# A change to a kernel

A Trainium2 kernel in raw Bass. Each change is traced through the code before it is run; then its result is given, and at the end why.

## The inputs

The reference program's inputs, by name, type and shape:

~~~text
L0_attn_x: float32 [8, 256, 128]
L0_attn_wq: float32 [1024, 128]
L0_attn_w_kv_down: float32 [64, 128]
L0_attn_w_k_up: float32 [1024, 64]
L0_attn_w_v_up: float32 [1024, 64]
L0_attn_wo: float32 [128, 1024]
L0_ffn_gate_w: float32 [128, 8]
L0_ffn_gate_b: float32 [8]
L0_ffn_w1: float32 [8, 128, 512]
L0_ffn_b1: float32 [8, 512]
L0_ffn_w2: float32 [8, 512, 128]
L0_ffn_b2: float32 [8, 128]
~~~

## The kernel

This version passes the check below. Parts that the changes do not touch are left out, as marked.

~~~python
from contextlib import ExitStack
import numpy as np
import concourse.bass as bass
from concourse import mybir
F32 = mybir.dt.float32
F32R = mybir.dt.float32r
BF16 = mybir.dt.bfloat16
I32 = mybir.dt.int32
U32 = mybir.dt.uint32
ALU = mybir.AluOpType
ACT = mybir.ActivationFunctionType
X_AXIS = mybir.AxisListType.X
P = 128
B, S, C = 8, 256, 128
NT = B * S // P
TPB = S // P
H, HD = 16, 64
HALF = HD // 2
LAT = 64
NG = 4
HPG = H // NG
NP = H // 2
NI = 2 * NG
E, FF = 8, 512
FB = FF // P
TOP_K = 2
NR = NT + E - 2
B1W = E * FF // P
BW = B1W + E * C // P
LN_EPS = 1e-5
NEG = -1e30
SW = P + S
def host_constants():
    f = np.float32
    inv = (f(1.0) / f(10000.0) ** (np.arange(0, HD, 2, dtype=f) / f(HD))).astype(f)
    ang = np.arange(S, dtype=f)[None, :] * np.tile(inv, HPG)[:, None]
# ... lines 37 to 49 left out
def wait(eng, s, v):
    if not isinstance(v, int) or v > 0:
        eng.wait_ge(s, v)
def build(nc, x, wqT, w_downT, w_kupT, w_vup, woT, gate_w, gate_b, w1, b1, w2, b2,
          c_rot, c_ident, c_mask, c_before, c_expert, c_excl, c_incl, c_tile, out):
    with ExitStack() as ctx:
        def sb(name, shape, dt=F32):
            return ctx.enter_context(nc.sbuf_tensor(name, shape, dt))
        def sem(name):
            return ctx.enter_context(nc.semaphore(name))
        bank = [ctx.enter_context(nc.psum_tensor(f"bank{i}", [P, 512], F32)) for i in range(8)]
        s_bank, t_bank, j_bank, o_bank, y_bank = bank[0:2], bank[2:4], bank[4:6], bank[6], bank[7]
        sorted_x = nc.dram_tensor("sorted_x", [NR * P, C], F32).ap()
        sorted_g = nc.dram_tensor("sorted_g", [NR * P, C], F32).ap()
# ... lines 64 to 78 left out
        ones16 = sb("ones16", [P, P], BF16)
        pos = sb("pos", [P, NT], U32)
# ... lines 81 to 100 left out
        def start_tensors():
            with ExitStack() as ph:
                t = {}
                for name, shape, dt in (
# ... lines 105 to 107 left out
                        ("gw", [C, E], F32), ("gw_h", [C, E], F32R), ("gw_l", [C, E], F32R), ("gb", [P, E], F32),
                        ("cex", [P, NT, E], F32), ("cexcl", [P, E, E], F32), ("cincl", [P, E, E], F32),
                        ("ctile", [1, NR, E], F32), ("cbef", [P, P], F32), ("cbef16", [P, P], BF16),
                        ("halfneg", [P, NT], F32), ("zeros", [P, C], F32),
                        ("st6", [P, NT, 6], F32), ("mv", [P, NT, 2], F32), ("veps", [P, NT], F32),
                        ("rstd", [P, NT], F32), ("lg", [P, NT, E], F32), ("top", [P, NT, E], F32),
                        ("topi", [P, NT, E], U32), ("topf", [P, NT, 2], F32), ("estar", [P, NT], F32),
                        ("hot", [P, NT, E], F32), ("hot16", [P, NT, E], BF16), ("cnt_i", [P, E], I32),
                        ("tiles_i", [P, E], I32), ("tiles_f", [P, E], F32), ("prod", [P, 2, E, E], F32),
                        ("excl", [P, E], F32), ("incl", [P, E], F32), ("base", [P, E], F32),
                        ("rank", [P, NT, E], F32), ("rank2", [P, NT, E], F32), ("posf", [P, NT], F32),
                        ("cmp", [1, NR, E], F32), ("tef", [1, NR], F32),
                        ("bias_in", [P, BW], F32), ("bias_rest", [P, 2, BW], F32), ("bias_parts", [P, 3, BW], BF16)):
                    t[name] = ph.enter_context(nc.sbuf_tensor(name, shape, dt))
                return t
        T = start_tensors()
        T["wq_in"] = w1_sb[:, 0:H * HD]
        T["wkup"] = w1_sb[:, H * HD:2 * H * HD]
        T["lgT"] = w1_sb[0:E, 2 * H * HD:2 * H * HD + NT * P]
        xsT = sb("xsT", [P, 2, P])
        hid = sb("hid", [P, 2, FF])
        hidT = sb("hidT", [P, 2, FB, P])
        xs = sb("xs", [P, 2, C])
        z = sb("z", [P, NR, C])
        NC_IN = 6
        x_in = [sem(f"x_in{q}") for q in range(4)]
# ... lines 134 to 159 left out
        latT_done = sem("latT_done")
        latT_high = sem("latT_high")
        latT_low = sem("latT_low")
        lat_turned = sem("lat_turned")
        lat_copied = sem("lat_copied")
        hot_ready = sem("hot_ready")
        cnt_done = sem("cnt_done")
        pos_ready = sem("pos_ready")
        tile_ready = sem("tile_ready")
        bias_step = sem("bias_step")
        bias_split = sem("bias_split")
        scattered = sem("scattered")
        proj_done = sem("proj_done")
        rope_done = sem("rope_done")
        staged_ready = sem("staged_ready")
        qk_in = [sem(f"qk_in{i}") for i in range(NG)]
        scores_done = sem("scores_done")
        masked_ready = sem("masked_ready")
        exp_done = sem("exp_done")
        rden_ready = sem("rden_ready")
        probs_ready = sem("probs_ready")
        probsT_done = sem("probsT_done")
        probsT_high = sem("probsT_high")
# ... lines 183 to 205 left out
        def program(eng, start, body, finish, experts):
            start()
            body(0, False)
            finish(0)
            experts()
            body(1, False)
            with eng.Fori(2, B - 1) as b:
                body(b, False)
            body(B - 1, True)
            finish(B - 1)
        def over_tiles(eng, step):
            step(-1, 1)
            step(0, 0)
# ... lines 219 to 224 left out
        def has(t, lead):
            return not isinstance(t, int) or 0 <= t + lead < NR
        def at(b, *which):
            return isinstance(b, int) and b in which
        def after(b, h):
            return (b, h + 1) if h + 1 < H else (b + 1, 0)
        def by_pool(b):
            return not at(b, 0, 1)
        block = ctx.enter_context(nc.Block())
        @block.sync
        def _(sp):
            def place(b, g):
# ... lines 237 to 239 left out
                for hh in range(HPG):
                    for half in range(2):
                        to = HD * (hh % 2) + HALF * half
                        sp.dma_start(qk_sb[to:to + HALF, :, 2 * g + hh // 2, :],
                                     staged[HALF * hh:HALF * (hh + 1), g % 2, half]).then_inc(qk_in[g], 16)
            def start():
                sp.sem_inc(out_done, 16)
                xv = x.rearrange("b (n p) c -> p (b n) c", p=P)
                def rows_in(q):
                    n = slice(q * NT // 4, (q + 1) * NT // 4)
                    sp.dma_start(x_sb[:, n, :], xv[:, n, :]).then_inc(x_in[q], 16)
                rows_in(0)
                sp.dma_start(T["wdnT"][:], w_downT).then_inc(wd_in, 16)
                sp.dma_start(T["gw"][:], gate_w).then_inc(wd_in, 16)
                sp.dma_start(ident[:], c_ident).then_inc(id_in, 16)
                sp.dma_start(T["wq_in"][:], wqT).then_inc(wq_in, 16)
                sp.dma_start(T["wkup"][:], w_kupT).then_inc(wk_in, 16)
                rows_in(1)
                sp.dma_start(rot[:], c_rot).then_inc(m_in, 16)
                sp.dma_start(T["wv_sb"][:], w_vup).then_inc(w_in, 16)
                sp.dma_start(T["wo_sb"][:], woT).then_inc(w_in, 16)
                for q in range(2, 4):
                    rows_in(q)
                for dst, src in (("cex", c_expert), ("cexcl", c_excl), ("cincl", c_incl),
                                 ("cbef", c_before), ("ctile", c_tile[0:1]),
                                 ("gb", gate_b.rearrange("(a e) -> a e", a=1).broadcast_to([P, E]))):
                    sp.dma_start(T[dst][:], src).then_inc(c_in, 16)
                sp.dma_start(mask[:, 0:P], c_mask).then_inc(m_in, 16)
                sp.dma_start(mask[:, 2 * P:3 * P], c_mask).then_inc(m_in, 16)
                sp.dma_start(T["bias_in"][:, 0:B1W], b1.rearrange("e (q f) -> (e q) f", f=B1W)).then_inc(fb_in, 16)
                sp.dma_start(T["bias_in"][:, B1W:BW], b2.rearrange("e (q f) -> (e q) f", f=BW - B1W)).then_inc(fb_in, 16)
                sp.wait_ge(zero_ready, 1)
                sp.dma_start(sorted_x.rearrange("(j p) c -> p j c", p=P),
                             T["zeros"][:].unsqueeze(1).broadcast_to([P, NR, C])).then_inc(zero_out, 16)
                for g in range(NG):
                    place(0, g)
                sp.wait_ge(wsplit_low, 4)
                sp.wait_ge(lg_done, 1)
                sp.dma_start(w1_sb[:].rearrange("p (e f) -> p e f", e=E), w1.rearrange("e c f -> c e f")).then_inc(f_in, 16)
                for k in range(FB):
                    sp.dma_start(w2_sb[:, k], w2.rearrange("e (k p) c -> k p e c", p=P)[k]).then_inc(f_in, 16)
                sp.wait_ge(bias_split, 1)
                for i in range(3):
                    sp.dma_start(b1_sb[i:i + 1, :].rearrange("a (p f) -> a p f", f=B1W),
                                 T["bias_parts"][:, i, 0:B1W]).then_inc(fb_spread, 16)
                    sp.dma_start(b2_sb[i:i + 1, :].rearrange("a (p f) -> a p f", p=P),
                                 T["bias_parts"][:, i, B1W:BW]).then_inc(fb_spread, 16)
            def store(b):
                ov = out.rearrange("b (n p) c -> b p n c", p=P)[bass.ds(b, 1)].rearrange("a p n c -> (a p) n c")
                sp.dma_start(ov, res[:]).then_inc(out_done, 16)
            def body(b, last):
                if not at(b, 0):
                    place(b, NG - 1)
                if not at(b, 0, 1):
                    sp.wait_ge(res_ready, b - 1)
                    sp.sem_inc(store_turn, 1)
                    store(b - 1)
                if not last:
                    for g in range(NG - 1):
                        place(b + 1, g)
                else:
                    sp.wait_ge(res_ready, B - 1)
                    store(0)
            def finish(b):
                if b == B - 1:
                    sp.wait_ge(res_ready, B)
                    store(b)
            def experts():
                sp.wait_ge(scattered, 16 * NT)
                def load(t, i):
                    wait(sp, xsT_done, t - 1)
                    sp.dma_start(xs[:, i, :], sorted_x[bass.ds(t * P, P), :]).then_inc(xs_in[i], 16)
                load(0, 0)
                load(1, 1)
                with sp.Fori(1, NR // 2) as m:
                    for i in range(2):
                        load(2 * m + i, i)
                for q in range(2):
                    n = slice(q * NR // 2, (q + 1) * NR // 2)
                    sp.wait_ge(g_ready, q + 1)
                    sp.dma_start(sorted_g.rearrange("(j p) c -> p j c", p=P)[:, n, :], z[:, n, :]).then_inc(g_out, 16)
# ... lines 321 to 323 left out
        def _(pool):
            def rotated(b, n):
                pool.wait_ge(rope_done, NI * b + n + 1)
                g = n // 2
                if g >= 2:
                    pool.wait_ge(qk_in[g - 2], 128 * b + 128)
                else:
                    wait(pool, qk_in[g + 2], 128 * b)
                pool.tensor_tensor(staged[:, g % 2, :, n % 2, :], rot_out[:, n % 2, :, 0:S], rot_out[:, n % 2, :, S:2 * S],
                                   op=ALU.add).then_inc(staged_ready, 1)
            def scale(b, h):
                pool.wait_ge(rden_ready, H * b + h + 1)
                wait(pool, probsT_done, H * b + h - 1)
                pool.sem_inc(scale_turn, 1)
                for i, c in enumerate(rows):
                    m = pool.tensor_scalar(probs[:, h % 2, c], pexp[:, h % 4, c], rden[:, h % 4, i:i + 1], 1.0,
                                           ALU.mult, ALU.mult)
                m.then_inc(probs_ready, 1)
            def split_biases():
                parts, rest = T["bias_parts"], T["bias_rest"]
                pool.wait_ge(fb_in, 32)
                pool.tensor_copy(parts[:, 0, :], T["bias_in"][:]).then_inc(bias_step, 1)
                pool.wait_ge(bias_step, 1)
                pool.tensor_tensor(rest[:, 0, :], T["bias_in"][:], parts[:, 0, :], op=ALU.subtract).then_inc(bias_step, 1)
                pool.wait_ge(bias_step, 2)
                pool.tensor_copy(parts[:, 1, :], rest[:, 0, :]).then_inc(bias_step, 1)
                pool.wait_ge(bias_step, 3)
                pool.tensor_tensor(rest[:, 1, :], rest[:, 0, :], parts[:, 1, :], op=ALU.subtract).then_inc(bias_step, 1)
                pool.wait_ge(bias_step, 4)
                pool.tensor_copy(parts[:, 2, :], rest[:, 1, :]).then_inc(bias_split, 1)
            def scatter(n):
                if n == 0:
                    pool.wait_ge(zero_out, 16)
                    pool.wait_ge(pos_ready, 1)
                pool.indirect_dma_start(
                    out=sorted_x, out_offset=bass.IndirectOffsetOnAxis(ap=pos[:, n:n + 1], axis=0),
                    in_=xn[:, n, :], in_offset=None).then_inc(scattered, 16)
            def gather(n):
                if n == 0:
                    pool.wait_ge(scattered, 16 * NT)
                    pool.wait_ge(g_out, 32)
                pool.indirect_dma_start(
                    out=gate[:, n, :], out_offset=None, in_=sorted_g,
                    in_offset=bass.IndirectOffsetOnAxis(ap=pos[:, n:n + 1], axis=0)).then_inc(g_in, 16)
            def start():
                pool.memset(T["zeros"][:], 0.0).then_inc(zero_ready, 1)
                pool.memset(mask[:, P:2 * P], 0.0)
                pool.memset(lat[:].bitcast(F32), 0.0)
                pool.memset(T["halfneg"][:], -0.5).then_inc(zero_ready, 1)
                pool.wait_ge(zero_ready, 2)
                def rstd(q):
                    n = slice(q * NT // 4, (q + 1) * NT // 4)
                    pool.wait_ge(var_ready, q + 1)
                    pool.tensor_tensor(T["rstd"][:, n], T["veps"][:, n], T["halfneg"][:, n],
                                       op=ALU.pow).then_inc(rstd_ready, 1)
                rstd(0)
                rstd(1)
                for n in range(NI):
                    if n in (2, 4):
                        rstd(n // 2 + 1)
                    rotated(0, n)
                split_biases()
            def body(b, last):
                for h in range(H):
                    if not (last and h == H - 1) and by_pool(after(b, h)[0]):
                        scale(*after(b, h))
                    if h == 1 and not at(b, 0):
                        rotated(b, NI - 1)
                    if h % 2 and h > 1 and not last:
                        rotated(b + 1, (h - 3) // 2)
                    if at(b, 0, 1) and h >= 4:
                        for n in ((2 * h - 8, 2 * h - 7) if h < 8 else (h,)):
                            (scatter, gather)[b](n)
            program(pool, start, body, lambda b: None, lambda: None)
        @block.vector
        def _(dve):
            step = [0]
            def then(ins):
                step[0] += 1
                ins.then_inc(dve_step, 1)
                dve.wait_ge(dve_step, step[0])
            def rotate(b, n, r):
                if r == 0:
                    dve.wait_ge(proj_done, NI * b + n + 1)
                    wait(dve, staged_ready, NI * b + n - 1)
                m = dve.tensor_tensor(rot_out[:, n % 2, r, :], j_bank[n % 2][:], rot[:, r, :], op=ALU.mult)
                if r == 1:
                    m.then_inc(rope_done, 1)
            def row_max(b, h):
                for i, c in enumerate(rows):
                    t = dve.tensor_tensor_reduce(masked[:, h % 2, c], s_bank[h % 2][:, c], mask[:, c], -1.0, -NEG * 1e8,
                                                 ALU.add, ALU.min, negmax[:, h % 2, i:i + 1])
                t.then_inc(masked_ready, 1)
            def denominators(b, h, ahead=True):
                dve.wait_ge(exp_done, H * b + h + 1)
                if ahead:
                    dve.wait_ge(scores_done, H * b + h + 3)
                dve.reciprocal(rden[:, h % 4, :], rowsum[:, h % 4, :]).then_inc(rden_ready, 1)
            def probs_low(b, h):
                dve.wait_ge(probsT_high, H * b + h + 1)
                dve.tensor_tensor(probsT[:, h % 2, 1, :], t_bank[h % 2][:, 0:SW], probsT[:, h % 2, 0, :].bitcast(F32),
                                  op=ALU.subtract).then_inc(probsT_ready, 1)
            def stats(q):
                dve.wait_ge(x_in[q], 16)
                n4 = range(q * NT // 4, (q + 1) * NT // 4)
                for n in n4:
                    last = dve.bn_stats(T["st6"][:, n, :], x_sb[:, n, :])
                then(last)
                for n in n4:
                    last = dve.bn_aggr(T["mv"][:, n, :], T["st6"][:, n, :])
                then(last)
                n = slice(q * NT // 4, (q + 1) * NT // 4)
                dve.tensor_scalar(T["veps"][:, n], T["mv"][:, n, 1], LN_EPS, None, ALU.add).then_inc(var_ready, 1)
            def normalise(q):
                dve.wait_ge(rstd_ready, q + 1)
                for n in range(q * NT // 4, (q + 1) * NT // 4):
                    dve.tensor_scalar(xn[:, n, :], x_sb[:, n, :], T["mv"][:, n, 0:1], T["rstd"][:, n:n + 1],
                                      ALU.subtract, ALU.mult).then_inc(xn_ready, 1)
            def turned_low(q):
                dve.wait_ge(xT_high, q + 1)
                c = slice(q * 512, (q + 1) * 512)
                dve.tensor_tensor(xnT_l[:, c], bank[q][:], xnT_h[:, c].bitcast(F32), op=ALU.subtract).then_inc(xT_low, 1)
            def route_top():
                hot, top, topi = T["hot"], T["top"], T["topi"]
                dve.wait_ge(lg_done, 1)
                then(dve.tensor_tensor(T["lg"][:], y_bank[:, 0:NT * E].rearrange("p (n e) -> p n e", e=E),
                                       T["gb"][:].unsqueeze(1).broadcast_to([P, NT, E]), op=ALU.add))
                for n in range(NT):
                    last = dve.max(top[:, n, :], T["lg"][:, n, :])
                then(last)
            def route_index():
                hot, top, topi = T["hot"], T["top"], T["topi"]
                for n in range(NT):
                    last = dve.max_index(topi[:, n, :], top[:, n, :], T["lg"][:, n, :])
                then(last)
                then(dve.tensor_copy(T["topf"][:], topi[:, :, 0:2]))
                then(dve.tensor_reduce(T["estar"][:], T["topf"][:], X_AXIS, ALU.max))
                then(dve.tensor_tensor(hot[:], T["cex"][:], T["estar"][:].unsqueeze(2).broadcast_to([P, NT, E]),
                                       op=ALU.is_equal))
                dve.tensor_copy(T["hot16"][:], hot[:]).then_inc(hot_ready, 1)
            def route_place():
                dve.wait_ge(cnt_done, 1)
                then(dve.tensor_scalar(T["cnt_i"][:], y_bank[:, 256:256 + E], float(P - 1), None, ALU.add))
                then(dve.tensor_scalar(T["tiles_i"][:], T["cnt_i"][:], 7, None, ALU.arith_shift_right))
                then(dve.tensor_copy(T["tiles_f"][:], T["tiles_i"][:]))
                tb = T["tiles_f"][:].unsqueeze(1).broadcast_to([P, E, E])
                prod, base, rank = T["prod"], T["base"], T["rank"]
                dve.tensor_tensor(prod[:, 0], T["cexcl"][:], tb, op=ALU.mult)
                then(dve.tensor_tensor(prod[:, 1], T["cincl"][:], tb, op=ALU.mult))
                dve.tensor_reduce(T["excl"][:], prod[:, 0], X_AXIS, ALU.add)
                then(dve.tensor_reduce(T["incl"][:], prod[:, 1], X_AXIS, ALU.add))
                then(dve.tensor_scalar(base[:], T["excl"][:], float(P), None, ALU.mult))
                then(dve.tensor_tensor(rank[:], y_bank[:, 0:NT * E].rearrange("p (n e) -> p n e", e=E),
                                       base[:].unsqueeze(1).broadcast_to([P, NT, E]), op=ALU.add))
                then(dve.tensor_tensor(T["rank2"][:], rank[:], T["hot"][:], op=ALU.mult))
                then(dve.tensor_reduce(T["posf"][:], T["rank2"][:], X_AXIS, ALU.add))
                dve.tensor_copy(pos[:], T["posf"][:]).then_inc(pos_ready, 1)
                then(dve.tensor_tensor(T["cmp"][:], T["incl"][0:1, :].unsqueeze(1).broadcast_to([1, NR, E]),
                                       T["ctile"][:], op=ALU.is_le))
                then(dve.tensor_reduce(T["tef"][:], T["cmp"][:], X_AXIS, ALU.add))
                dve.tensor_scalar(tile_e[:], T["tef"][:], float(E - 1), None, ALU.min).then_inc(tile_ready, 1)
            def start():
                def weight_low(n, lo, hi, whole, k):
                    dve.wait_ge(wsplit_high, n + 1)
                    dve.scalar_tensor_tensor(out=lo, in0=whole, scalar=k, in1=hi.bitcast(F32), op0=ALU.mult,
                                             op1=ALU.subtract).then_inc(wsplit_low, 1)
                def latents_low(q):
                    dve.wait_ge(latT_high, q + 1)
                    c = slice(q * 512, (q + 1) * 512)
                    dve.tensor_tensor(latT[LAT:P, c], bank[6][LAT:P, :], latT[LAT:P, c].bitcast(F32),
                                      op=ALU.subtract).then_inc(latT_low, 1)
                dve.memset(ones16[:], 1.0).then_inc(hot_ready, 1)
                stats(0)
                normalise(0)
                weight_low(0, T["wdnT_l"][:], T["wdnT_h"][:], T["wdnT"][:], 1.0)
                weight_low(1, T["gw_l"][:], T["gw_h"][:], T["gw"][:], 1.0)
                turned_low(0)
                weight_low(2, wq_l[:], wq_h[:], T["wq_in"][:], HD ** -0.5)
                weight_low(3, wk_l[:], wk_h[:], T["wkup"][:], 1.0)
                latents_low(0)
                stats(1)
                dve.wait_ge(m_in, 48)
                for n in range(NI):
                    rotate(0, n, 0)
                    rotate(0, n, 1)
                    q = n // 2
                    if n in (0, 2, 4):
                        normalise(q + 1)
                    if n in (1, 3):
                        stats(q + 2)
                    if n in (2, 4, 6):
                        turned_low(q)
                    if n == 7:
                        dve.wait_ge(zero_ready, 2)
                        for h in range(2):
                            dve.wait_ge(scores_done, h + 1)
                            row_max(0, h)
                    if n in (3, 5, 7):
                        latents_low(q)
                dve.wait_ge(scores_done, 3)
                dve.wait_ge(exp_done, 1)
                row_max(0, 2)
                dve.wait_ge(c_in, 16 * NC_IN)
                dve.tensor_copy(T["cbef16"][:], T["cbef"][:]).then_inc(hot_ready, 1)
                denominators(0, 0, ahead=False)
            def latents(b):
                if at(b, 0):
                    dve.wait_ge(lat_copied, 1)
                wait(dve, pv_done, H * b)
                dve.tensor_copy(lat[:, :, :, LAT:2 * LAT], lat_all[:, bass.ds(2 * b, 2), :, :].bitcast(F32)
                                .rearrange("p n s l -> p s n l")).then_inc(lat_ready, 1)
            def gate_product(b):
                dve.wait_ge(y_done, b + 1)
                dve.wait_ge(g_in, 16 * NT)
                dve.wait_ge(out_done, 16 * b)
                dve.tensor_tensor(gated[:].rearrange("p n c -> p (n c)"), y_bank[:, 0:2 * C],
                                  gate[:, bass.ds(2 * b, 2), :].rearrange("p n c -> p (n c)"),
                                  op=ALU.mult).then_inc(y_read, 1)
            def residual(b):
                dve.wait_ge(y_read, b + 1)
                dve.tensor_tensor(res[:], gated[:], x_sb[:, bass.ds(2 * b, 2), :], op=ALU.add).then_inc(res_ready, 1)
            def body(b, last):
                for h in range(H):
                    if not (last and h == H - 1):
                        denominators(*after(b, h), ahead=(h + 3 < H or not last))
                    if h + 3 < H:
                        row_max(b, h + 3)
                    elif not last:
                        row_max(b + 1, h + 3 - H)
                    probs_low(b, h)
                    if h == 0:
                        latents(b)
                        if not at(b, 0, 1):
                            rotate(b, NI - 1, 1)
                    elif not last:
                        if h % 2:
                            rotate(b + 1, h // 2, 0)
                        else:
                            rotate(b + 1, h // 2 - 1, 1)
                    if h == 2 and not at(b, 0, 1):
                        gate_product(b - 1)
                    if h == 3 and not at(b, 0, 1):
                        residual(b - 1)
                    if at(b, 0) and h in (0, 1, 3):
                        (route_top, route_index, None, route_place)[h]()
                    if last and h == 8:
                        dve.wait_ge(out_done, 16 * (B - 1))
                        then(dve.tensor_tensor(y_keep[:], y_keep[:], gate[:, 0:2, :], op=ALU.mult))
                        dve.tensor_tensor(res[:], y_keep[:], x_sb[:, 0:2, :], op=ALU.add).then_inc(res_ready, 1)
            def finish(b):
                if b == 0:
                    rotate(1, NI - 1, 1)
                    dve.wait_ge(y_done, 1)
                    dve.tensor_copy(y_keep[:].rearrange("p n c -> p (n c)"), y_bank[:, 0:2 * C]).then_inc(y_read, 1)
                else:
                    dve.wait_ge(out_done, 16 * B)
                    gate_product(b)
                    residual(b)
            def experts():
                def step(t, i):
                    o = 1 - i
                    if has(t, 2):
                        dve.wait_ge(xsT_done, t + 3)
                        wait(dve, h_done, t + 1)
                        dve.tensor_copy(xsT[:, i, :], bank[i][:, 0:P]).then_inc(xsT_ready, 1)
                    if has(t, 0):
                        dve.wait_ge(hidT_done, t + 1)
                        wait(dve, e_done, t - 1)
                        dve.tensor_copy(hidT[:, i].rearrange("p k n -> p (k n)"), t_bank[i][:]).then_inc(hidT_ready, 1)
                    if has(t, -1):
                        dve.wait_ge(e_done, t)
                        dve.tensor_scalar(z[:, bass.ds(t - 1, 1), :].rearrange("p a c -> p (a c)"), bank[6 + o][:, 0:C],
                                          float(TOP_K), None, ALU.mult).then_inc(z_ready, 1)
                dve.wait_ge(xsT_done, 1)
                dve.tensor_copy(xsT[:, 0, :], bank[0][:, 0:P]).then_inc(xsT_ready, 1)
                over_tiles(dve, step)
            program(dve, start, body, finish, experts)
        @block.scalar
        def _(act):
            def exponentials(b, h):
                act.wait_ge(masked_ready, H * b + h + 1)
                wait(act, probs_ready, H * b + h - 3)
                for i, c in enumerate(rows):
                    e = act.activation(pexp[:, h % 4, c], masked[:, h % 2, c], ACT.Exp, bias=negmax[:, h % 2, i:i + 1],
                                       scale=-1.0, accum_out=rowsum[:, h % 4, i:i + 1])
                e.then_inc(exp_done, 1)
            def scale(b, h):
                act.wait_ge(rden_ready, H * b + h + 1)
                wait(act, probsT_done, H * b + h - 1)
                for i, c in enumerate(rows):
                    m = act.mul(probs[:, h % 2, c], pexp[:, h % 4, c], rden[:, h % 4, i:i + 1])
                m.then_inc(probs_ready, 1)
            def probs_high(b, h):
                act.wait_ge(probsT_done, H * b + h + 1)
                wait(act, pv_done, H * b + h - 1)
                act.copy(probsT[:, h % 2, 0, :], t_bank[h % 2][:, 0:SW]).then_inc(probsT_high, 1)
            def ctx_out(b, p):
                act.wait_ge(pv_done, H * b + 2 * p + 2)
                if p == 0:
                    wait(act, y_done, b)
                act.copy(ctxT[:, p, :], o_bank[:, 0:S]).then_inc(ctx_ready, 1)
            def start():
                act.wait_ge(wd_in, 32)
                act.copy(T["wdnT_h"][:], T["wdnT"][:]).then_inc(wsplit_high, 1)
                act.copy(T["gw_h"][:], T["gw"][:]).then_inc(wsplit_high, 1)
                def latents_copied(q):
                    act.wait_ge(lat_turned, q + 1)
                    act.copy(lat_all[:, q * NT // 4:(q + 1) * NT // 4].rearrange("p n s l -> p (n s l)"),
                             bank[7][:]).then_inc(lat_copied, 1)
                for q in range(4):
                    c = slice(q * 512, (q + 1) * 512)
                    act.wait_ge(xT_done, q + 1)
                    act.copy(xnT_h[:, c], bank[q][:]).then_inc(xT_high, 1)
                    if q == 3:
                        exponentials(0, 0)
                    if q == 0:
                        act.wait_ge(wq_in, 16)
                        act.mul(wq_h[:], T["wq_in"][:], HD ** -0.5).then_inc(wsplit_high, 1)
                    if q == 1:
                        act.wait_ge(vo_done, 1)
                        for i in range(2):
                            act.copy(vo_sb[:, 4 * i:4 * i + 4, :].rearrange("p n c -> p (n c)"), bank[2 + i][:]).then_inc(vo_ready, 1)
                    act.wait_ge(latT_done, q + 1)
                    act.copy(latT[:, c], bank[6][:]).then_inc(latT_high, 1)
                    if q == 0:
                        act.wait_ge(wk_in, 16)
                        act.copy(wk_h[:], T["wkup"][:]).then_inc(wsplit_high, 1)
                    act.wait_ge(lgT_done, q + 1)
                    act.copy(T["lgT"][:, c], bank[q][0:E, :]).then_inc(lgT_ready, 1)
                    if q > 0:
                        latents_copied(q - 1)
                latents_copied(3)
                exponentials(0, 1)
                scale(0, 0)
            def body(b, last):
                for h in range(H):
                    if h + 2 < H:
                        exponentials(b, h + 2)
                    elif not last:
                        exponentials(b + 1, h + 2 - H)
                    if not by_pool(after(b, h)[0]):
                        scale(*after(b, h))
                    probs_high(b, h)
                    if h == 0 and not at(b, 0, 1):
                        ctx_out(b - 1, NP - 1)
                    if h % 2 == 0 and h > 0:
                        ctx_out(b, h // 2 - 1)
            def finish(b):
                ctx_out(b, NP - 1)
            def experts():
                def step(t, i):
                    if has(t, 1):
                        act.wait_ge(h_done, t + 2)
                        wait(act, hidT_done, t)
                        act.activation(hid[:, 1 - i, :], j_bank[1 - i][:], ACT.Gelu).then_inc(hid_ready, 1)
                over_tiles(act, step)
                for q in range(2):
                    n = slice(q * NR // 2, (q + 1) * NR // 2)
                    act.wait_ge(z_ready, (q + 1) * NR // 2)
                    act.activation(z[:, n, :], z[:, n, :], ACT.Silu).then_inc(g_ready, 1)
            program(act, start, body, finish, experts)
        @block.tensor
        def _(pe):
            def split_matmul(o, lhs, rhs, start=True, stop=True):
                (lh, ll), (rh, rl) = lhs, rhs
                pe.matmul(o, lh, rh, start=start, stop=False)
                pe.matmul(o, lh, rl, start=False, stop=False)
                return pe.matmul(o, ll, rh, start=False, stop=stop)
            def project(b, n):
                g = n // 2
                wait(pe, rope_done, NI * b + n - 1)
                for half in range(2):
                    c = slice((2 * g + half) * P, (2 * g + half + 1) * P)
                    o, t = j_bank[n % 2][:, half * S:(half + 1) * S], bass.ds(b * S, S)
                    if n % 2 == 0:
                        m = split_matmul(o, (wq_h[:, c], wq_l[:, c]), (xnT_h[:, t], xnT_l[:, t]))
                    else:
                        pe.matmul(o, wk_h[:, c], latT[:, t], start=True, stop=False)
                        m = pe.matmul(o, wk_l[:, c], latT[:, t], start=False, stop=True)
                m.then_inc(proj_done, 1)
            def scores(b, h):
# ... lines 705 to 711 left out
            def turn(b, h):
                pe.wait_ge(probs_ready, H * b + h + 1)
                wait(pe, probsT_ready, H * b + h - 1)
                for k in range(3):
                    t = pe.transpose(t_bank[h % 2][:, k * P:(k + 1) * P], probs[:, h % 2, k * P:(k + 1) * P], ident[:])
                t.then_inc(probsT_done, 1)
            def values(b, h):
                if h == 0:
                    pe.wait_ge(lat_ready, b + 1)
                if h % 2 == 0:
                    wait(pe, ctx_ready, NP * b + h // 2)
                pe.wait_ge(probsT_ready, H * b + h + 1)
                c = slice(LAT, 3 * LAT) if h % 2 == 0 else slice(0, 2 * LAT)
                split_matmul(o_bank[:, 0:S], [lat[:, k, 0, c] for k in range(2)],
                             [probsT[:, h % 2, k, 0:S] for k in range(2)], start=(h % 2 == 0), stop=False)
                split_matmul(o_bank[:, P:S], [lat[:, k, 1, c] for k in range(2)],
                             [probsT[:, h % 2, k, S:SW] for k in range(2)], start=False,
                             stop=(h % 2 == 1)).then_inc(pv_done, 1)
            def output(b, p):
                if p == 0:
                    wait(pe, y_read, b)
                pe.wait_ge(ctx_ready, NP * b + p + 1)
                for i in range(2):
                    m = pe.matmul(y_bank[:, i * C:(i + 1) * C], ctxT[:, p, i * P:(i + 1) * P], vo_sb[:, p, :],
                                  start=(p == 0 and i == 0), stop=(p == NP - 1), skip_group_check=True)
                if p == NP - 1:
                    m.then_inc(y_done, 1)
            def turn_rows(q):
                for n in range(q * NT // 4, (q + 1) * NT // 4):
                    pe.wait_ge(xn_ready, n + 1)
                    t = pe.transpose(bank[q][:, (n % 4) * P:(n % 4 + 1) * P], xn[:, n, :], ident[:])
                t.then_inc(xT_done, 1)
            def count_tokens():
                hot16 = T["hot16"]
                pe.wait_ge(hot_ready, 3)
                pe.matmul(y_bank[:, 0:NT * E], T["cbef16"][:], hot16[:].rearrange("p n e -> p (n e)"),
                          start=True, stop=False, skip_group_check=True)
                for n in range(NT - 1):
                    pe.matmul(y_bank[:, (n + 1) * E:NT * E].rearrange("p (n e) -> p n e", e=E), ones16[:],
                              hot16[:, n:n + 1, :].broadcast_to([P, NT - 1 - n, E]),
                              start=False, stop=(n == NT - 2), skip_group_check=True)
                for n in range(NT):
                    m = pe.matmul(y_bank[:, 256:256 + E], ones16[:], hot16[:, n, :], start=False, stop=(n == NT - 1),
                                  skip_group_check=True)
                m.then_inc(cnt_done, 1)
            def start():
                def latents_of(q):
                    c = slice(q * 512, (q + 1) * 512)
                    if q == 0:
                        pe.wait_ge(wsplit_low, 2)
                    pe.wait_ge(xT_low, q + 1)
                    wait(pe, latT_low, q)
# ... lines 764 to 803 left out
                for n in range(NT):
                    m = pe.transpose(y_bank[:, n * E:(n + 1) * E], T["lgT"][:, n * P:(n + 1) * P], ident[0:E, 0:E])
                m.then_inc(lg_done, 1)
            def body(b, last):
                for h in range(H):
                    if h + 3 < H:
                        scores(b, h + 3)
                    elif not last:
                        scores(b + 1, h + 3 - H)
                    turn(b, h)
                    if h > 0:
                        values(b, h - 1)
                    elif not at(b, 0, 1):
                        values(b - 1, H - 1)
                    if at(b, 0) and h == 2:
                        count_tokens()
                    if at(b, 0) and h == 7:
                        pe.wait_ge(pos_ready, 1)
                        for p in range(3):
                            output(b, p)
                    elif h == 1 and not at(b, 0, 1):
                        output(b - 1, NP - 1)
                    elif h % 2 and h >= (9 if at(b, 0) else 3):
                        output(b, h // 2 - 1)
                    if h % 2 == 0 and not last:
                        project(b + 1, h // 2)
            def finish(b):
                values(b, H - 1)
                output(b, NP - 1)
            def experts():
                pe.wait_ge(fb_spread, 96)
                pe.wait_ge(f_in, 16 * (1 + FB))
                pe.wait_ge(tile_ready, 1)
                pe.wait_ge(masked_ready, H + 3)
                pe.wait_ge(rope_done, 2 * NI)
                pe.wait_ge(y_read, 1)
                def experts_of(first, count):
                    return nc.values_load_multi_w_load_instructions(
                        tile_e[0:1, bass.ds(first, count)], engines=[mybir.EngineType.PE], min_val=0, max_val=E - 1)[1]
                ids = [None] * 4
                def turn_tile(t, i):
                    pe.wait_ge(xs_in[i], (t - i) * 8 + 16)
                    wait(pe, xsT_ready, t - 1)
                    pe.transpose(bank[i][:, 0:P], xs[:, i, :], ident[:]).then_inc(xsT_done, 1)
                def step(t, i):
                    o = 1 - i
                    if i == 0 or at(t, -1):
                        lo, hi = (0, 4) if not isinstance(t, int) else (max(0, i + 1 - t), min(4, i + NR - t))
                        ids[lo:hi] = experts_of(t - i + lo - 1, hi - lo)
                    if has(t, 1):
                        e = ids[2 + i]
                        pe.wait_ge(xsT_ready, t + 2)
                        wait(pe, hid_ready, t)
                        pe.matmul(j_bank[o][:], ones16[0:3, :], b1_sb[:, bass.ds(e * FF, FF)], start=True, stop=False)
                        pe.matmul(j_bank[o][:], xsT[:, o, :], w1_sb[:, bass.ds(e * FF, FF)],
                                  start=False, stop=True).then_inc(h_done, 1)
                    if has(t, 2):
                        turn_tile(t + 2, i)
                    if has(t, 0):
                        pe.wait_ge(hid_ready, t + 1)
                        wait(pe, hidT_ready, t - 1)
                        for k in range(FB):
                            m = pe.transpose(t_bank[i][:, k * P:(k + 1) * P], hid[:, i, k * P:(k + 1) * P], ident[:])
                        m.then_inc(hidT_done, 1)
                    if has(t, -1):
                        e = ids[i]
                        pe.wait_ge(hidT_ready, t)
                        wait(pe, z_ready, t - 2)
                        pe.matmul(bank[6 + o][:, 0:C], ones16[0:3, :], b2_sb[:, bass.ds(e * C, C)], start=True, stop=False)
                        for k in range(FB):
                            m = pe.matmul(bank[6 + o][:, 0:C], hidT[:, o, k, :],
                                          w2_sb[:, k, :, :].rearrange("p e c -> p (e c)")[:, bass.ds(e * C, C)],
                                          start=False, stop=(k == FB - 1))
                        m.then_inc(e_done, 1)
                turn_tile(0, 0)
                over_tiles(pe, step)
                pe.wait_ge(z_ready, NR)
            program(pe, start, body, finish, experts)
def kernel(**inputs):
# ... lines 883 to 886 left out
    arrays = {
        "x": g["L0_attn_x"],
        "wqT": by_half(g["L0_attn_wq"]),
        "w_downT": np.tile(g["L0_attn_w_kv_down"].T, (1, 2)),
        "w_kupT": np.tile(by_half(g["L0_attn_w_k_up"]), (2, 1)),
# ... lines 892 to 903 left out
    aps = {k: nc.dram_tensor(f"in_{k}", v.shape, mybir.dt.from_np(v.dtype), kind="ExternalInput").ap()
           for k, v in arrays.items()}
    out = nc.dram_tensor("out", (B, S, C), F32, kind="ExternalOutput").ap()
# ... lines 907 to 910 left out
~~~

## The check

Each version is built for the chip and then run in the instruction-level simulator with its race detector on. The run must end, and the outputs must be finite and agree with the reference within bounds. A version can fail by a data race, a semaphore race, a deadlock, NaN or inf, wrong values, a read of memory that it has not written, or a refusal by the build. The simulator fills memory that was never written with NaN and refuses most reads of bytes that still belong to an earlier tile. The race detector takes semaphore waits and drains, with what follows from them, as order. Queue order serves between TensorE's matmuls and transposes, except in the row-tile case below; on another engine it does not order a compute instruction's write after an earlier compute instruction's read, whatever the distance. It also counts as data races, when nothing orders them, two engines on one PSUM bank and 32-partition quadrant, reads included; two matmuls from different row tiles of one tiling mode into one bank and quadrant; and two Pool instructions in which different Q7 cores both read or both write the same 16 partitions, the cores being counted from each operand's start partition. A wait on an engine's compute instruction covers its earlier compute instructions. Most reads of SBUF or PSUM bytes last written under another tensor's name are refused, padding included.

## Change 1, to the kernel above

~~~diff
--- before.py
+++ after.py
@@ -114,8 +114,8 @@
                         ("topi", [P, NT, E], U32), ("topf", [P, NT, 2], F32), ("estar", [P, NT], F32),
                         ("hot", [P, NT, E], F32), ("hot16", [P, NT, E], BF16), ("cnt_i", [P, E], I32),
                         ("tiles_i", [P, E], I32), ("tiles_f", [P, E], F32), ("prod", [P, 2, E, E], F32),
-                        ("excl", [P, E], F32), ("incl", [P, E], F32), ("base", [P, E], F32),
-                        ("rank", [P, NT, E], F32), ("rank2", [P, NT, E], F32), ("posf", [P, NT], F32),
+                        ("base", [P, E], F32),
+                        ("rank", [P, NT, E], F32), ("counts", [P, NT * E + E], F32),
                         ("cmp", [1, NR, E], F32), ("tef", [1, NR], F32),
                         ("bias_in", [P, BW], F32), ("bias_rest", [P, 2, BW], F32), ("bias_parts", [P, 3, BW], BF16)):
                     t[name] = ph.enter_context(nc.sbuf_tensor(name, shape, dt))
@@ -166,7 +166,8 @@
         cnt_done = sem("cnt_done")
         pos_ready = sem("pos_ready")
         tile_ready = sem("tile_ready")
-        bias_step = sem("bias_step")
+        pool_step = sem("pool_step")
+        cnt_read = sem("cnt_read")
         bias_split = sem("bias_split")
         scattered = sem("scattered")
         proj_done = sem("proj_done")
@@ -339,18 +340,42 @@
                     m = pool.tensor_scalar(probs[:, h % 2, c], pexp[:, h % 4, c], rden[:, h % 4, i:i + 1], 1.0,
                                            ALU.mult, ALU.mult)
                 m.then_inc(probs_ready, 1)
+            step = [0]
+            def then(ins):
+                step[0] += 1
+                ins.then_inc(pool_step, 1)
+                pool.wait_ge(pool_step, step[0])
             def split_biases():
                 parts, rest = T["bias_parts"], T["bias_rest"]
                 pool.wait_ge(fb_in, 32)
-                pool.tensor_copy(parts[:, 0, :], T["bias_in"][:]).then_inc(bias_step, 1)
-                pool.wait_ge(bias_step, 1)
-                pool.tensor_tensor(rest[:, 0, :], T["bias_in"][:], parts[:, 0, :], op=ALU.subtract).then_inc(bias_step, 1)
-                pool.wait_ge(bias_step, 2)
-                pool.tensor_copy(parts[:, 1, :], rest[:, 0, :]).then_inc(bias_step, 1)
-                pool.wait_ge(bias_step, 3)
-                pool.tensor_tensor(rest[:, 1, :], rest[:, 0, :], parts[:, 1, :], op=ALU.subtract).then_inc(bias_step, 1)
-                pool.wait_ge(bias_step, 4)
+                then(pool.tensor_copy(parts[:, 0, :], T["bias_in"][:]))
+                then(pool.tensor_tensor(rest[:, 0, :], T["bias_in"][:], parts[:, 0, :], op=ALU.subtract))
+                then(pool.tensor_copy(parts[:, 1, :], rest[:, 0, :]))
+                then(pool.tensor_tensor(rest[:, 1, :], rest[:, 0, :], parts[:, 1, :], op=ALU.subtract))
                 pool.tensor_copy(parts[:, 2, :], rest[:, 1, :]).then_inc(bias_split, 1)
+            def add_up(v, width):
+                half = width // 2
+                while half >= 1:
+                    o = v[..., 0:half]
+                    ins = pool.tensor_tensor(o, v[..., 0:half], v[..., half:2 * half], op=ALU.add)
+                    then(ins)
+                    half //= 2
+            def route_place():
+                counts, prod, base, rank = T["counts"], T["prod"], T["base"], T["rank"]
+                pool.wait_ge(cnt_read, 1)
+                then(pool.tensor_scalar(T["cnt_i"][:], counts[:, NT * E:], float(P - 1), None, ALU.add))
+                then(pool.tensor_scalar(T["tiles_i"][:], T["cnt_i"][:], 7, None, ALU.arith_shift_right))
+                then(pool.tensor_copy(T["tiles_f"][:], T["tiles_i"][:]))
+                tb = T["tiles_f"][:].unsqueeze(1).broadcast_to([P, E, E])
+                pool.tensor_tensor(prod[:, 0], T["cexcl"][:], tb, op=ALU.mult)
+                then(pool.tensor_tensor(prod[:, 1], T["cincl"][:], tb, op=ALU.mult))
+                add_up(prod[:], E)
+                then(pool.tensor_scalar(base[:], prod[:, 0, :, 0], float(P), None, ALU.mult))
+                then(pool.tensor_tensor(rank[:], counts[:, 0:NT * E].rearrange("p (n e) -> p n e", e=E),
+                                        base[:].unsqueeze(1).broadcast_to([P, NT, E]), op=ALU.add))
+                then(pool.tensor_tensor(rank[:], rank[:], T["hot"][:], op=ALU.mult))
+                add_up(rank[:], E)
+                pool.tensor_copy(pos[:], rank[:, :, 0]).then_inc(pos_ready, 1)
             def scatter(n):
                 if n == 0:
                     pool.wait_ge(zero_out, 16)
@@ -385,6 +410,8 @@
                 split_biases()
             def body(b, last):
                 for h in range(H):
+                    if at(b, 0) and h == 2:
+                        route_place()
                     if not (last and h == H - 1) and by_pool(after(b, h)[0]):
                         scale(*after(b, h))
                     if h == 1 and not at(b, 0):
@@ -444,7 +471,7 @@
                 c = slice(q * 512, (q + 1) * 512)
                 dve.tensor_tensor(xnT_l[:, c], bank[q][:], xnT_h[:, c].bitcast(F32), op=ALU.subtract).then_inc(xT_low, 1)
             def route_top():
-                hot, top, topi = T["hot"], T["top"], T["topi"]
+                top = T["top"]
                 dve.wait_ge(lg_done, 1)
                 then(dve.tensor_tensor(T["lg"][:], y_bank[:, 0:NT * E].rearrange("p (n e) -> p n e", e=E),
                                        T["gb"][:].unsqueeze(1).broadcast_to([P, NT, E]), op=ALU.add))
@@ -452,33 +479,18 @@
                     last = dve.max(top[:, n, :], T["lg"][:, n, :])
                 then(last)
             def route_index():
-                hot, top, topi = T["hot"], T["top"], T["topi"]
+                top, topi = T["top"], T["topi"]
                 for n in range(NT):
                     last = dve.max_index(topi[:, n, :], top[:, n, :], T["lg"][:, n, :])
                 then(last)
                 then(dve.tensor_copy(T["topf"][:], topi[:, :, 0:2]))
                 then(dve.tensor_reduce(T["estar"][:], T["topf"][:], X_AXIS, ALU.max))
-                then(dve.tensor_tensor(hot[:], T["cex"][:], T["estar"][:].unsqueeze(2).broadcast_to([P, NT, E]),
+                then(dve.tensor_tensor(T["hot"][:], T["cex"][:], T["estar"][:].unsqueeze(2).broadcast_to([P, NT, E]),
                                        op=ALU.is_equal))
-                dve.tensor_copy(T["hot16"][:], hot[:]).then_inc(hot_ready, 1)
-            def route_place():
-                dve.wait_ge(cnt_done, 1)
-                then(dve.tensor_scalar(T["cnt_i"][:], y_bank[:, 256:256 + E], float(P - 1), None, ALU.add))
-                then(dve.tensor_scalar(T["tiles_i"][:], T["cnt_i"][:], 7, None, ALU.arith_shift_right))
-                then(dve.tensor_copy(T["tiles_f"][:], T["tiles_i"][:]))
-                tb = T["tiles_f"][:].unsqueeze(1).broadcast_to([P, E, E])
-                prod, base, rank = T["prod"], T["base"], T["rank"]
-                dve.tensor_tensor(prod[:, 0], T["cexcl"][:], tb, op=ALU.mult)
-                then(dve.tensor_tensor(prod[:, 1], T["cincl"][:], tb, op=ALU.mult))
-                dve.tensor_reduce(T["excl"][:], prod[:, 0], X_AXIS, ALU.add)
-                then(dve.tensor_reduce(T["incl"][:], prod[:, 1], X_AXIS, ALU.add))
-                then(dve.tensor_scalar(base[:], T["excl"][:], float(P), None, ALU.mult))
-                then(dve.tensor_tensor(rank[:], y_bank[:, 0:NT * E].rearrange("p (n e) -> p n e", e=E),
-                                       base[:].unsqueeze(1).broadcast_to([P, NT, E]), op=ALU.add))
-                then(dve.tensor_tensor(T["rank2"][:], rank[:], T["hot"][:], op=ALU.mult))
-                then(dve.tensor_reduce(T["posf"][:], T["rank2"][:], X_AXIS, ALU.add))
-                dve.tensor_copy(pos[:], T["posf"][:]).then_inc(pos_ready, 1)
-                then(dve.tensor_tensor(T["cmp"][:], T["incl"][0:1, :].unsqueeze(1).broadcast_to([1, NR, E]),
+                dve.tensor_copy(T["hot16"][:], T["hot"][:]).then_inc(hot_ready, 1)
+            def tile_experts():
+                dve.wait_ge(pos_ready, 1)
+                then(dve.tensor_tensor(T["cmp"][:], T["prod"][0:1, 1, :, 0].unsqueeze(1).broadcast_to([1, NR, E]),
                                        T["ctile"][:], op=ALU.is_le))
                 then(dve.tensor_reduce(T["tef"][:], T["cmp"][:], X_AXIS, ALU.add))
                 dve.tensor_scalar(tile_e[:], T["tef"][:], float(E - 1), None, ALU.min).then_inc(tile_ready, 1)
@@ -564,8 +576,8 @@
                         gate_product(b - 1)
                     if h == 3 and not at(b, 0, 1):
                         residual(b - 1)
-                    if at(b, 0) and h in (0, 1, 3):
-                        (route_top, route_index, None, route_place)[h]()
+                    if at(b, 0) and h in (0, 1, 8):
+                        (route_top if h == 0 else route_index if h == 1 else tile_experts)()
                     if last and h == 8:
                         dve.wait_ge(out_done, 16 * (B - 1))
                         then(dve.tensor_tensor(y_keep[:], y_keep[:], gate[:, 0:2, :], op=ALU.mult))
@@ -617,6 +629,10 @@
                 act.wait_ge(probsT_done, H * b + h + 1)
                 wait(act, pv_done, H * b + h - 1)
                 act.copy(probsT[:, h % 2, 0, :], t_bank[h % 2][:, 0:SW]).then_inc(probsT_high, 1)
+            def read_counts():
+                act.wait_ge(cnt_done, 1)
+                act.copy(T["counts"][:, 0:NT * E], y_bank[:, 0:NT * E])
+                act.copy(T["counts"][:, NT * E:], y_bank[:, 256:256 + E]).then_inc(cnt_read, 1)
             def ctx_out(b, p):
                 act.wait_ge(pv_done, H * b + 2 * p + 2)
                 if p == 0:
@@ -661,13 +677,15 @@
                         exponentials(b, h + 2)
                     elif not last:
                         exponentials(b + 1, h + 2 - H)
+                    probs_high(b, h)
                     if not by_pool(after(b, h)[0]):
                         scale(*after(b, h))
-                    probs_high(b, h)
                     if h == 0 and not at(b, 0, 1):
                         ctx_out(b - 1, NP - 1)
                     if h % 2 == 0 and h > 0:
                         ctx_out(b, h // 2 - 1)
+                    if at(b, 0) and h == 4:
+                        read_counts()
             def finish(b):
                 ctx_out(b, NP - 1)
             def experts():
@@ -815,10 +833,10 @@
                         values(b, h - 1)
                     elif not at(b, 0, 1):
                         values(b - 1, H - 1)
-                    if at(b, 0) and h == 2:
+                    if at(b, 0) and h == 3:
                         count_tokens()
                     if at(b, 0) and h == 7:
-                        pe.wait_ge(pos_ready, 1)
+                        pe.wait_ge(cnt_read, 1)
                         for p in range(3):
                             output(b, p)
                     elif h == 1 and not at(b, 0, 1):
~~~

### Trace

1. Hunks in order.
- Tensors: `excl`, `incl`, `rank2`, `posf` go; `counts` [P, 136] F32 comes.
- Semaphores: `bias_step` becomes `pool_step`; `cnt_read` is new.
- Pool: `then`, `add_up` and `route_place` are new; `split_biases` uses `then`; `route_place()` is called at b=0, h=2.
- Vector: `route_place` is removed; `tile_experts` runs at b=0, h=8 and reads `T["prod"][0:1, 1, :, 0]`.
- Scalar: `read_counts` at b=0, h=4 reads `y_bank`; `probs_high` moves before `scale`.
- PE: `count_tokens` moves from h=2 to h=3; the wait at h=7 is on `cnt_read` instead of `pos_ready`.

2. Space. Removed: 32 + 32 + 512 + 64 = 640 bytes per partition. Added: 136 * 4 = 544. The set shrinks, so no space question arises.

3. `counts`, first write before first read. `act.copy(T["counts"][:, 0:NT * E], ...)` fills columns 0..127 and the second copy fills 128..135 from `y_bank[:, 256:264]`. The second carries `cnt_read`, and a wait on it covers the first. Pool reads 128..135 and 0..127 after `pool.wait_ge(cnt_read, 1)`. GPSIMD has no PSUM port by the Trainium skill's PSUM page; every operand in Pool's `route_place` is SBUF, so moving the PSUM read to ScalarE satisfies that rule.

4. Does ScalarE's read of `y_bank` collide with another engine? Earlier accesses: VectorE's read in `route_top`, then `hot_ready` from `route_index`; PE waits `hot_ready` 3 (ones16, cbef16, hot16) before `count_tokens`. ScalarE waits `cnt_done` 1, on the last count matmul. Later accesses: `output(0, 0)` at h=7 waits `cnt_read` 1. VectorE next touches the bank after `y_done`. No overlap on the bank is left.

5. Pool step counts. `split_biases` makes `pool_step` 4 through four `then` calls. `route_place`: cnt_i 5, tiles_i 6, tiles_f 7, the second product 8, tree sum 9, 10, 11, base 12, rank 13, product with hot 14, tree sum 15, 16, 17. Only Pool increments it, and each wait follows its increment in the same stream. `body(0, False)` has an integer b and is called once; inside the `Fori` b is not an integer, so `at` is false. No foreign increment can meet a wait.

6. The first product has no `then`. `prod[:, 0]` and `prod[:, 1]` are disjoint, and the wait after the second covers the first. All these operands start at partition 0 and span 128, so each Q7 core keeps its own 16 partitions. The GPSIMD page warns about cross-core reads; none occur here.

7. `add_up` values. With width 8: half 4 adds columns 4..7 into 0..3, half 2 adds 2..3 into 0..1, half 1 adds 1 into 0. The in-place output is the same access pattern as the first input, so each element is read before its own replacement, and the second input is disjoint. A wait separates the levels. `prod[:, 0, :, 0]` is the old `excl`, `prod[:, 1, :, 0]` the old `incl`. `rank` after the one-hot product sums to the old `posf`; small integers are exact in fp32. `pos[:]` and `rank[:, :, 0]` are both [128, 16].

8. Inputs of Pool's `route_place`. `cexcl` and `cincl` arrive by DMA on `c_in`; Pool has no wait on it. VectorE's `dve.wait_ge(c_in, 16 * NC_IN)` precedes its `hot_ready`, which leads to PE's `cnt_done`, ScalarE's `cnt_read` and Pool. `hot` is written before that same `hot_ready`. The chain orders all three. `T["cnt_i"]` and `T["tiles_i"]` are int32 and the shift takes integer 7; the Trainium skill does not say that Pool refuses an arithmetic shift in this form. That is left as builder risk.

9. Does Pool blocking at h=2 close a cycle? Reaching ScalarE h=4 needs PE turn(0,4), values(0,3), VectorE denominators(0,5) at its h=4, and count_tokens at PE h=3. VectorE waits `staged_ready` in `rotate`: (1,0,0) at h=1 needs 7, (1,1,0) at h=3 needs 8, both supplied by Pool's start. (1,2,0) at h=5 needs 9, from `rotated(1, 0)` after `route_place`, but VectorE h=4 is already past. `project(1, 2)` at PE h=4 needs `rope_done` 9, from VectorE h=2. Hence `cnt_read` comes without Pool, Pool resumes, and VectorE proceeds.

10. VectorE h=8 waits `pos_ready`. Pool reaches it after `cnt_read` alone and needs no later VectorE work. PE h=7 waits `cnt_read` from ScalarE h=4, whose inputs come from PE h≤4. No cycle.

11. ScalarE swap. `probs_high(0, 0)` waits `probsT_done` 1; `turn(0, 0)` needs `probs_ready` 1, from `scale(0, 0)` in start. At h=7, `probs_high(0, 7)` waits turn(0,7), which needs scale(0,7), issued at h=6; its `pv_done` 6 comes from values(0,5) at PE h=6. At h=15, `probs_high(0, 15)` needs scale(0,15) from h=14, then scale(1,0) follows. PE before each turn(h) needs nothing from scale(h+1): `output` and `values` use ctx_out results of earlier ScalarE steps. For b ≥ 2 Pool scales and the swap has no effect. `probs` reuse is still guarded by `wait(act, probsT_done, H * b + h - 1)`.

12. `start_tensors` closes its stack, so `xsT`, `hid`, `hidT`, `xs`, `z` can take the bytes of `T`. Is `tile_experts` at h=8, later than the old h=3, finished before those writes? SP's experts wait `scattered` 256, which covers Pool's `route_place` through `pos`, but `pos` alone does not cover VectorE's reads of `prod`, `cmp`, `tef`. Before that SP passes `place(1, 2)`, whose source is staged by `rotated(1, 5)`, which waits `rope_done` 14, incremented by VectorE at h=12, after h=8. The waits inside `place` are left out and are not guessed; the diff leaves them alone. Independently, PE's `tile_ready` wait orders ScalarE's `hid` writes.

13. VectorE's own `xsT` write waits `xsT_done`, from PE after `tile_ready` and `rope_done` 16. That closes VectorE's write after its own reads, and Pool's reads too, since `rotate(1, 2, 0)` waited on Pool's later `staged_ready`. PE's `hot16` reads precede `cnt_done` in the same chain.

14. Scatter and tile table. `scatter(0)` at Pool h=4 still waits `pos_ready` 1, so the DMA sees landed `pos`. `tile_experts` waits `pos_ready`, which covers the last `prod` write; [1, E] with step E broadcasts to [1, NR, E]. `tile_ready` still follows the `tile_e` write.

15. PE loses `pos_ready` at h=7. That wait protected VectorE's `y_bank` reads in the removed block; the only reads now are ScalarE's, covered by `cnt_read`. Expert ids keep `tile_ready`.

16. Forecast: no race, cycle or value change follows from the printed lines. The riskiest new access is VectorE's late read of `prod` in recycled bytes, closed by `rope_done` and `tile_ready` ahead of the expert writes; the Pool integer shift is the residual build risk. A pass is expected.

Verdict before the run: it passes the check (chance of passing: 77 in 100).

### Result

The version was refused by the build.

~~~text
AssertionError: tensor_scalar on nc.gpsimd: op0=arith_shift_right and op1=bypass must each be one of bypass, add, subtract, mult, max, min, is_equal, is_gt, is_ge, is_le, is_lt, the Pool engine's TENSOR_SCALAR op set (neuron-cc: NCC_IXCG966 "Instruction engine check failed (Pool)"; a bit-vector op pair is a Vector-engine-only form there, NCC_IBIR766). not_equal and the bit-vector ops run on nc.vector.tensor_scalar; divide, pow, mod and abs_max on neither engine's tensor_scalar
  line 424, in _: program(pool, start, body, lambda b: None, lambda: None)
  line 209, in program: body(0, False)
  line 414, in body: route_place()
  line 367, in route_place: then(pool.tensor_scalar(T["tiles_i"][:], T["cnt_i"][:], 7, None, ALU.arith_shift_right))
~~~

## Trying a fix

The message refuses `arith_shift_right` as op0 of `tensor_scalar` on `nc.gpsimd`; Pool's listed set has add, subtract, mult, max, min and comparisons, and op1 is only the default bypass. The line is the `T["tiles_i"]` shift by 7 in Pool's new `route_place`, which the change moved from VectorE. Steps 8 and 16 named it only as a risk. The other printed Pool `tensor_scalar` calls use add or mult. The repair must give ceil(count / 128) from allowed operations. With count c, (c + 63.5) / 128 is exact in fp32 and its fraction is never one half. Adding 8388608 = 2^23 makes fp32 round it to the nearest integer, which is the ceiling, and subtracting 2^23 recovers it. This keeps the placement on Pool and needs no int32 cast.

~~~diff
--- before.py
+++ after.py
@@ -364,7 +364,7 @@
                 counts, prod, base, rank = T["counts"], T["prod"], T["base"], T["rank"]
                 pool.wait_ge(cnt_read, 1)
-                then(pool.tensor_scalar(T["cnt_i"][:], counts[:, NT * E:], float(P - 1), None, ALU.add))
-                then(pool.tensor_scalar(T["tiles_i"][:], T["cnt_i"][:], 7, None, ALU.arith_shift_right))
-                then(pool.tensor_copy(T["tiles_f"][:], T["tiles_i"][:]))
+                then(pool.tensor_scalar(T["tiles_f"][:], counts[:, NT * E:], (P - 1) / 2.0, 1.0 / P, ALU.add, ALU.mult))
+                then(pool.tensor_scalar(T["tiles_f"][:], T["tiles_f"][:], 8388608.0, None, ALU.add))
+                then(pool.tensor_scalar(T["tiles_f"][:], T["tiles_f"][:], 8388608.0, None, ALU.subtract))
                 tb = T["tiles_f"][:].unsqueeze(1).broadcast_to([P, E, E])
                 pool.tensor_tensor(prod[:, 0], T["cexcl"][:], tb, op=ALU.mult)
~~~

Only add, mult and subtract remain, so the refusal goes. Counts 0, 1, 128 and 129 give 0, 1, 1 and 2. Three `then` calls replace three, so `pool_step` still ends at 17, and each in-place step is separated by a wait. `cnt_i` and `tiles_i` merely stay allocated, so the layout is unchanged. The remaining risk is a fault behind the first, such as the ellipsis slices in `add_up` or a late race. A pass is likelier than not. Chance of passing: 77 in 100.

The patched version failed with a semaphore race.

~~~text
SemaphoreRace: Pool (I-564) increments semaphore 154:probs_ready from 32 to 33 and is not ordered after PE (I-3817)'s wait for it >= 32, which can be met by Activation (I-2212) (incremented it to 32) and also by this update: on hardware the wait may pass after either.
~~~

### A second try, on top of the first

The first fault is gone: the build accepts `route_place`, and a second fault that the refusal hid now shows. ScalarE's `scale(1, 15)` brings `probs_ready` to 32, which PE's `turn(1, 15)` awaits; Pool's `scale(2, 0)` makes it 33. Pool waits `rden_ready` 33 and `probsT_done` 31. `rden_ready` 33 follows VectorE's `probs_low(1, 14)`, hence `probsT_high` 31. Before the change that copy stood behind `scale(1, 15)` on ScalarE, so the chain covered increment 32. The swap put `probs_high` first, so nothing orders 33 after 32 or after PE's wait; step 11 checked deadlock only. The repair must order the one handover from ScalarE to Pool. A Pool wait for 32 does that and keeps the swap; inside the `Fori`, where Pool makes every increment, `at(b, 2)` is false.

~~~diff
--- before.py
+++ after.py
@@ -336,4 +336,6 @@
                 pool.wait_ge(rden_ready, H * b + h + 1)
                 wait(pool, probsT_done, H * b + h - 1)
+                if at(b, 2):
+                    pool.wait_ge(probs_ready, H * b)
                 pool.sem_inc(scale_turn, 1)
                 for i, c in enumerate(rows):
~~~

`scale(2, 0)` is the only Pool call with integer b equal to 2, so the wait is for 32, and 33 comes after ScalarE's increment. That also protects ScalarE's own wait for 32 in `exponentials(2, 3)`. No cycle arises: `scale(1, 15)` needs `rden_ready` 32 and `probsT_done` 30, and no Pool work behind this wait. The remaining risk is a later race at the handover or in left-out lines, or wrong values. A pass is likely. Chance of passing: 85 in 100.

The patched version passed the check.

The run confirms that both faults are gone; the wait alone ended the race, though nothing was run on a chip. The patch cures: Pool's increment now follows ScalarE's to 32. It gives up any overlap of `scale(2, 0)` with ScalarE's `scale(1, 15)`. Restoring the `scale`, `probs_high` order would serve too, without the swap. "step 11 checked deadlock only" is false: it also checked that "`probs` reuse is still guarded". "`scale(2, 0)` is the only Pool call with integer b equal to 2" holds only among the calls of `scale`: `body(1, False)` also calls `rotated(b + 1, (h - 3) // 2)`, which does not contain the new wait.

## Why change 1 failed

The builder's rule comes from its message: Pool's `tensor_scalar` has a fixed op set, and a shift is outside it. Before the change the shift stood under `dve.tensor_scalar`, and being a Vector instruction protected it. Dtypes, shapes and memory play no part.

The race detector's rule is that an increment which a `>=` wait did not count, and which could meet that wait in place of a counted one, must be ordered after that wait or after the increments that the wait counted. ScalarE's old instruction order supplied the second through VectorE.

On a chip. The build refuses this version, so no program exists and nothing reaches a chip.

The trace in hindsight. Step 8 left the fault open. It reached the exact instruction and left it as builder risk, with a permission assumed rather than found. The printed diff showed an integer shift going from `dve` to `pool`, while every other printed Pool `tensor_scalar` uses only `mult` or `add`. That made the op set the first thing to settle.

Step 11 is false where it says that for b ≥ 2 "the swap has no effect". The handover to Pool at b=2 relied on ScalarE's old order, as the second run showed. Step 16's "no race" rests on that sentence and falls with it. The patched version orders the handover by a wait of Pool's own.

To carry over. When a change moves instructions from VectorE to Pool, check each ALU op against Pool's set for that instruction form, as well as the operands' memory. When it reorders one engine's stream, recheck each order that other engines drew from the old sequence, and with it any semaphore that more than one engine increments.
